# A change to a kernel

A Trainium2 kernel in Tile. Each change is traced through the code before it is run; then its result is given, and at the end why.

## The inputs

The reference program's inputs, by name, type and shape:

~~~text
x: float32 [16, 256, 28, 28]
L0_conv_centroids1: float32 [256, 16, 9]
L0_conv_wsub1: float32 [256, 9, 256]
L0_conv_bn1_gamma: float32 [256]
L0_conv_bn1_beta: float32 [256]
L0_conv_bn1_mean: float32 [256]
L0_conv_bn1_var: float32 [256]
L0_conv_centroids2: float32 [256, 16, 9]
L0_conv_wsub2: float32 [256, 9, 256]
L0_conv_bn2_gamma: float32 [256]
L0_conv_bn2_beta: float32 [256]
L0_conv_bn2_mean: float32 [256]
L0_conv_bn2_var: float32 [256]
L0_conv_se_w1: float32 [256, 16]
L0_conv_se_b1: float32 [16]
L0_conv_se_w2: float32 [16, 256]
L0_conv_se_b2: float32 [256]
~~~

## The kernel

This version passes the check below. Parts that the changes do not touch are left out, as marked.

~~~python
from contextlib import ExitStack
import concourse.bass as bass
import concourse.tile as tile
from concourse import mybir
from concourse.masks import make_block_diagonal
from concourse._compat import with_exitstack
F32 = mybir.dt.float32
I32 = mybir.dt.int32
U32 = mybir.dt.uint32
AF = mybir.ActivationFunctionType
ALU = mybir.AluOpType
AX = mybir.AxisListType
PSUM = bass.MemoryType.PSUM
DRAM = bass.MemoryType.DRAM
P = 128
# ... lines 16 to 19 left out
RT = 14
N = RT * W
PTW = RT * PW
K = 16
S = 9
NS = 9
NST = 18
# ... lines 27 to 31 left out
MAPC = 7
HROW = NPAD - 1
# ... lines 34 to 42 stand in the diff
    (5, "A11", 0, KO), (6, "S1", 0, KO[:7]), (7, "S1", 0, KO[7:]), (8, "S3", 1, KO), (9, "S2", 0, KO),
    (10, "S4", 2, KO), (11, "A12", 3, KO), (12, "A22", 0, KO),
)
ROLES = {
    ("lg", 0): (0, 1), "nb": 2, ("lg", 1): (3, 0), ("lg", 2): (2, 3), "na": (0, 1, 2, 3), ("lg", 3): (0, 1),
    "acc": (1, 2), "small": (0, 1),
}
EARLY = {
    ("lg", 0): ((0, 1), (2, 3), (0, 1), (2, 3)), ("nb", 0): 0, ("na", 0): (1, 0, 2, 3),
    ("lg", 1): ((1, 2), (3, 1), (2, 3), (0, 3)), ("nb", 1): 2, ("na", 1): (1, 0, 3, 2),
    ("lg", 2): ((1, 0), (3, 1), (3, 2), (1, 0)), ("nb", 2): 3, ("na", 2): (0, 2, 3, 1),
    ("lg", 3): ((2, 1), (0, 2), (0, 2), (2, 1)), ("lg", 4): ((0, 3), (3, 0), (2, 3), (0, 1)),
    "acc": {4: 0, 6: 1, 7: 3}, "small": {4: 1},
}
# ... lines 57 to 62 stand in the diff
    g, j = h & 7, h >> 3
    return g >> 1, g & 1, j >> 2, j & 3
TAPS = ((0, 8, 6), (4, 12, 14), (2, 10, 1))
PIECES = ((0, 0), (0, 2), (2, 0), (1, 0), (2, 2), (1, 2))
def tap_row(s):
# ... lines 68 to 75 stand in the diff
    tc: tile.TileContext,
    x: bass.AP,
# ... lines 78 to 84 left out
    konst: bass.AP,
# ... lines 86 to 95 left out
):
    nc = tc.nc
    B, C, _ = x.shape
    NB = C // P
    RED = se_w1.shape[1]
    const = ctx.enter_context(tc.tile_pool(name="const", bufs=1))
    dram = ctx.enter_context(tc.tile_pool(name="dram", bufs=1, space=DRAM))
    small = ctx.enter_context(tc.tile_pool(name="small", bufs=2))
    p_ring = ctx.enter_context(tc.tile_pool(name="p_ring", bufs=1, space=PSUM))
    one = const.tile([P, 1], F32, name="one")
# ... lines 106 to 112 left out
    def fixed(u, kind):
        return None if u["step"] is None else EARLY.get((kind, u["step"] // 2))
    def banks(name, step=None, role=None, tag=None):
        if tag is not None:
            pass
        elif step is None:
            spin[0] = (spin[0] + 1) % 4
            tag = spin[0]
        else:
            tag = (role - step // 2) % 4
        return p_ring.tile([P, 2, 512], F32, tag=f"ps{tag}", name=name)
    def bank(name, step=None, role=None, tag=None):
        return banks(name, step, role, tag)[:, 0, :]
    def after(u, n):
        return None if u["step"] is None else u["step"] + n
# ... lines 128 to 131 left out
    home1.append(dram.tile([C, 2, HROW], F32, name="home1_x"))
    home2.append(dram.tile([C, 2, HROW], F32, name="home2_x"))
# ... lines 134 to 136 left out
    d_sk = dram.tile([C, S * K], F32, name="d_sk")
    d_ks = dram.tile([C, S * K], F32, name="d_ks")
    d_wa = dram.tile([2 * C, 4 * C], F32, name="d_wa")
    d_wb = dram.tile([C, C], F32, name="d_wb")
    d_ws = {n: dram.tile([P, NS, P], F32, name=f"d_w{n}") for n in ("S1", "S2", "S3", "S4")}
    d_sc = dram.tile([1, C], F32, name="d_sc")
    d_h0 = dram.tile([C, NPAD], F32, name="d_h0")
# ... lines 144 to 150 stand in the diff
        return pts[i].rearrange("p s n -> p (s n)")[:, n0 : n0 + n]
# ... lines 152 to 166 left out
    wts = {}
    def load_wd(l, hh, eng=None):
        t = wpool.tile([P, 4, 4, 32], F32, tag=f"wd{hh}", name=f"wd{hh}")
        src = wd1 if l is None else d_wd[l]
        (eng or nc.sync).dma_start(t.rearrange("p a b c -> p (a b c)"), src[:, 512 * hh : 512 * hh + 512])
        wts["wd", hh] = t
    def load_cw(l, hh, eng=None, which="ba"):
        for n, src in (("cwb", cwb1 if l == 0 else d_cwb), ("cwa", cwa1 if l == 0 else d_cwa)):
# ... lines 175 to 182 left out
    def load_w(l, n, eng=None):
        hh, o = SLOTS[n]
# ... lines 185 to 191 left out
    def load_s(n):
# ... lines 193 to 198 left out
        (nc.gpsimd if n in ("S2", "S4") else nc.vector).tensor_tensor(wl[n], wl[a], wl[b], op)
# ... lines 200 to 212 left out
    first = io.tile([P, 1568], F32, tag="pb", name="first")
# ... lines 214 to 225 left out
        for first, step in RAW:
# ... lines 227 to 229 left out
    nc.scalar.activation(pts[1].rearrange("p s n -> p (s n)"), one.to_broadcast([P, 8 * PTW]), AF.Copy)
# ... lines 231 to 238 left out
    load_cw(0, 0, which="b")
# ... lines 240 to 246 stand in the diff
    ones_b = kst[:, 176:304].rearrange("p (m n) -> p m n", m=4)
    hpads = [io.tile([P, NPAD], F32, tag="pc", name="hpad", bufs=4) for _ in range(NB)]
    xpads = [io.tile([P, NPAD], F32, tag="pc", name="xpad", bufs=4) for _ in range(NB)]
    qs = {
        "pair": [const.tile([P, 2, N], F32, name=f"qp{i}") for i in range(NQ["pair"])],
        "one": [const.tile([P, N], F32, name=f"qo{i}") for i in range(NQ["one"])],
    }
    nc.gpsimd.tensor_scalar(gmat, gmat, 1.0 / 8.0, None, op0=ALU.mult)
# ... lines 255 to 260 left out
        nc.gpsimd.tensor_scalar(t, src, eps, None, op0=ALU.add)
# ... lines 262 to 266 left out
    def setup_bn():
        nc.vector.tensor_scalar_mul(nb2_sb, vecs[:, :, 8], -1.0)
        for l in range(2):
# ... lines 270 to 275 left out
            nc.vector.tensor_sub(sh, be, sh)
# ... lines 277 to 283 stand in the diff
        return sq
    def center_add(wf, c0, w, sq, step=None):
        ps = small_bank("sqp", step)
        nc.tensor.matmul(ps[:, :w], lhsT=nhalf_sb, rhs=sq[:, :w], start=True, stop=True)
        nc.vector.tensor_add(wf[:, c0 : c0 + w], wf[:, c0 : c0 + w], ps[:, :w])
    def center_sum(wf, n):
        nc.vector.tensor_reduce(cst[:, : n // K], wf.rearrange("p (g k) -> p g k", k=K), axis=AX.X, op=ALU.add)
        nc.scalar.activation(cst[:, : n // K], cst[:, : n // K], AF.Copy, scale=1.0 / K)
# ... lines 292 to 296 left out
        for c0 in range(0, n, 256):
# ... lines 298 to 314 left out
    def mean_off(hh, c0, c1, mid=None):
# ... lines 316 to 328 left out
    def tap_scale(hh, h, n=8, eng=None):
# ... lines 330 to 342 left out
    def gn_stats(b, k):
        if k == 0:
            gst[b] = (
                small.tile([P, NB, 2, 6], F32, name="gn_st"),
                small.tile([P, NB, 2], F32, name="gn_mv"),
# ... lines 348 to 378 left out
    def raw_means(k):
        ps = raws.pop(("ps", k))
        m2 = piece(16)
# ... lines 382 to 403 left out
        nc.vector.tensor_tensor(ms, ps[:, 16:32], raws["m2", 0], ALU.mult)
# ... lines 405 to 414 left out
        nc.gpsimd.tensor_tensor(ms, raws["m2", k], sc, ALU.mult)
# ... lines 416 to 423 left out
    def border(u, p):
        v = flat(u["pt", p]).rearrange("p (s r w) -> p s r w", s=8, w=W)
        tm, t = raws["term", u["hh"]], u["t"]
        first = u["hh"] == 0 and t == 0 and p == 0
# ... lines 428 to 431 left out
        row = v[:, :, (RT - 1) * t, :]
# ... lines 433 to 491 left out
    def patches(u, p):
# ... lines 493 to 496 left out
        for dy, dx in PIECES:
            step = 16 if dx else 8
# ... lines 499 to 504 left out
    def side(u, p, n):
        if early(u):
            return flat(u["pt", p])[:, N * n : N * n + N].rearrange("p (r w) -> p r w", w=W)
        return u["pt", p][:, n, :].rearrange("p (r w) -> p r w", w=PW)[:, :, :W]
    def logits(u, mm):
        bs = []
# ... lines 511 to 524 left out
    def exps(u, mm):
# ... lines 526 to 529 left out
    def wide_copy(u, mm):
# ... lines 531 to 534 left out
    def wide_turn(u, mm):
        z = io.tile([P, 4 * N], F32, tag="pb", name="z")
        nc.vector.transpose(z, u["e", mm].rearrange("p i n -> p (i n)"))
        u["z", mm] = z
    def wide_max(u, mm):
# ... lines 540 to 544 left out
    def wide_sub(u, mm):
        z, mx = u["z", mm]
        zk = z.rearrange("p (g k) -> p g k", k=K)
        nc.gpsimd.tensor_tensor(zk, zk, mx.unsqueeze(2).to_broadcast([P, N // 4, K]), ALU.subtract)
    def wide_back(u, mm):
        z, _ = u.pop(("z", mm))
        nc.vector.transpose(u["e", mm].rearrange("p i n -> p (i n)"), z)
# ... lines 552 to 570 stand in the diff
            es = u["e", mm]
            for i in range(4):
                for r in range(2):
                    nc.tensor.matmul(
                        bs[32 * i : 32 * i + 32, r, :N],
                        lhsT=wts["cwb", u["hh"]][64 * r : 64 * r + 64, mm, i, :],
                        rhs=es[64 * r : 64 * r + 64, i, :],
                        start=(mm == 0), stop=(mm == 3),
                    )
        u["nb"] = bs
    def split_r(u):
        u["r"] = rpool.tile([P, N], F32, tag="r", name="r")
        nc.scalar.activation(u["r"], u["nb"][:, 0, :N], AF.Identity, bias=zero, scale=m_hi)
    def join_r(u):
# ... lines 585 to 588 left out
    def split_q(u):
        q = qs["one"][u["qi", 4]]
        nc.scalar.activation(q, u["nb"][:, 0, :N], AF.Identity, bias=zero, scale=m_lo)
        u["q", 8] = q
    def join_q(u):
        q = u["q", 8]
        nc.vector.scalar_tensor_tensor(q, u.pop("nb")[:, 1, :N], m_hi, q, op0=ALU.mult, op1=ALU.add)
    def recip_dve(u):
        nc.vector.reciprocal(u["r"], u["r"])
# ... lines 598 to 605 stand in the diff
            nc.vector.stream_shuffle(rb, u["r"], mask_of(8))
        else:
            rb = rpool.tile([P, 2, N], F32, tag="rb", name="rb", bufs=4)
            for r in range(2):
                nc.vector.stream_shuffle(rb[:, r, :], u["r"], mask_of(2 * mm + r))
        u["rb", mm] = rb
    def pair(u, mm):
        return qs["pair"][u["qi", mm]]
    def scale_q(u, mm):
        q = u["q", 8] if mm == 4 else pair(u, mm)
        nc.gpsimd.tensor_tensor(q, q, u.pop(("rb", mm)), ALU.mult)
    def copy_a(u, mm):
# ... lines 618 to 623 stand in the diff
            u["q", 2 * mm + r] = pair(u, mm)[:, r, :]
        nc.vector.tensor_mul(pair(u, mm), u.pop(("na", mm))[:, :, :N], rb)
# ... lines 626 to 632 stand in the diff
                start=first and n == 0, stop=last and n == len(ks) - 1,
            )
    def mix(out_u, mm, in0, in1):
        if mm == 4:
            nc.gpsimd.tensor_tensor(out_u["q", 8], in0["q", 8], in1["q", 8], ALU.subtract)
        else:
            nc.gpsimd.tensor_tensor(pair(out_u, mm), pair(in0, mm), pair(in1, mm), ALU.subtract)
# ... lines 640 to 653 left out
    def acc_copy(l, b, dst, key):
        nc.scalar.copy(place(l, b, dst), acc_of(l, key))
        accs.pop(key)
    def acc_add(l, b, dst, key, other=(), op=ALU.add, pop=True):
# ... lines 658 to 664 left out
    def reg_add(l, b, dst, a0, a1):
        nc.gpsimd.tensor_tensor(place(l, b, dst), place(l, b, a0), place(l, b, a1), ALU.add)
    def norm_out(l, b, o, t, src=None):
        sc, sh = bn[l]
        r = region(l, b, o, t)
        src = r if src is None else src
# ... lines 671 to 679 left out
    def norm_both(b, o):
# ... lines 681 to 688 left out
    def to_home2(b, o, r, src=None):
# ... lines 690 to 701 left out
    def code_spread(o):
# ... lines 703 to 707 left out
        nc.vector.tensor_reduce(csum[:, NB + o : NB + o + 1], c2[:, : S * K], axis=AX.X, op=ALU.min)
        nc.vector.tensor_reduce(mean, g, axis=AX.X, op=ALU.add)
        nc.vector.tensor_scalar_mul(mean, mean, 1.0 / K)
        nc.vector.tensor_sub(d, g, mean.unsqueeze(2).to_broadcast([P, S, K]))
        nc.vector.tensor_scalar_max(c2[:, 256 : 256 + S * K], c2[:, 256 : 256 + S * K], 0.0)
        pk = small.tile([P, K], F32, name="pk")
        nc.vector.tensor_reduce(
            pk, c2[:, 256 : 256 + S * K].rearrange("p (s k) -> p k s", k=K), axis=AX.X, op=ALU.add
        )
        nc.vector.tensor_reduce(posn[:, o : o + 1], pk, axis=AX.X, op=ALU.max)
# ... lines 718 to 724 stand in the diff
        idx["turned", o] = turned
    def rank_keep(o):
        nc.sync.dma_start(view(d_sc, o * P, [[32, 4], [1, 32]]), idx["turned", o][::32, :])
    def h0_keep(o):
        nc.sync.dma_start(d_h0[o * P : (o + 1) * P, :], hpads[o])
    def rank_row():
        row = io.tile([P, 1568], F32, tag="pb", name="row")
        nc.sync.dma_start(row[:, :C], view(d_sc, 0, [[0, P], [1, C]]))
        nc.sync.dma_start(row[:, C : 3 * C], before)
        idx["row"] = row
    def rank_make(o):
        row = idx["row"]
# ... lines 737 to 742 left out
    def rank_sum(o):
# ... lines 744 to 816 left out
    def prep_keep(dst):
        nc.sync.dma_start(dst, pw.pop("st")[:, 512:1536])
    def prep_cw0():
        st = stage()
        for g in range(8):
            nc.sync.dma_start(
                st[16 * g : 16 * g + 16, : 32 * S].rearrange("p (g s) -> p g s", s=S),
                view(d_ks, g * 32 * S * K, [[S, K], [S * K, 32], [1, S]]),
            )
    def prep_cwa():
# ... lines 827 to 834 stand in the diff
        src = st[:, : 32 * S].rearrange("p (m i s) -> p m i s", i=4, s=S)
        f = st[:, 512:1536].rearrange("p (m i n) -> p m i n", i=4, n=32)
        for m in range(2 * part, 2 * part + 2):
            nc.gpsimd.tensor_copy(f[:, m], m_b[:, m % 4, :].unsqueeze(1).to_broadcast([P, 4, 32]))
            nc.gpsimd.tensor_mul(f[:, m], f[:, m], src[:, m, :, 8:9].to_broadcast([P, 4, 32]))
            nc.gpsimd.tensor_add(f[:, m], f[:, m], ones_b[:, m % 4, :].unsqueeze(1).to_broadcast([P, 4, 32]))
    def sums_of():
        return {w: pw["st"][:, 3 * P * i : 3 * P * i + 3 * P] for i, w in enumerate(("A11", "A21", "A12", "A22"))}
    def sums_load(k0):
# ... lines 844 to 853 left out
    def sums_make():
        f = sums_of()
        for dst, a, b, op in (
            ("A22", "A21", "A22", ALU.add), ("A21", "A11", "A21", ALU.subtract),
            ("A11", "A22", "A11", ALU.subtract), ("A12", "A12", "A11", ALU.subtract),
        ):
            nc.gpsimd.tensor_tensor(f[dst], f[a], f[b], op)
    def sums_put(k0):
# ... lines 862 to 866 left out
    def se_hidden(b, step=None, tag=None):
# ... lines 868 to 878 left out
    def se_gate(b, step=None, tag=None):
# ... lines 880 to 892 left out
        nc.scalar.activation(y, y, AF.Copy, scale=se[b][:, k : k + 1])
    def finish_norm(b, k):
# ... lines 895 to 903 left out
    def finish_sum(b, k):
# ... lines 905 to 907 left out
    def finish_relu(b, k):
        nc.scalar.activation(ys[b, k], ys[b, k], AF.Relu)
    def finish_add(b, k):
# ... lines 911 to 967 left out
    def norm_ahead(b, o, dst=None):
        sc, sh = bn[1]
        src = region(1, b, o, 0)
# ... lines 971 to 999 left out
    def store(b, k, dst=None, eng=None):
# ... lines 1001 to 1007 left out
    def flags():
# ... lines 1009 to 1014 left out
        nc.vector.tensor_scalar(csum[:, NB:], csum[:, NB:], -1.0, None, op0=ALU.mult)
# ... lines 1016 to 1019 left out
    def flag_sum():
        ps = bank("flp", tag=2)[:, :1]
        nc.tensor.matmul(ps[0:1], lhsT=fl[:, 3:4], rhs=fl[:, 0:1], start=True, stop=True)
        nc.vector.tensor_copy(fi, ps[0:1])
# ... lines 1024 to 1029 stand in the diff
    for l in range(2):
        for b in range(B):
            for r, (hh, t) in enumerate(BLOCKS):
# ... lines 1033 to 1054 stand in the diff
                at(*(QUEUE[2 * j + p]), raw, u, p) if j else None
                at(*BORDER[2 * j + p], border, u, p)
            else:
# ... lines 1058 to 1074 stand in the diff
        at(g, 1.05, split_r, u)
        at(g, 1.2 if j > 1 else 1.055, join_r, u)
        at(g, 1.25, recip_dve, u)
# ... lines 1078 to 1085 stand in the diff
                if j == 1:
                    at(4, (0.815, 0.835, 0.847, 0.847)[i], spread, u, mm)
                else:
                    at(*((g - 1, 2.05 if i == 4 - len(kept) and j > 1 else 1.4 + 0.01 * i) if j else (2, 0.14)), spread, u, mm)
                at(g, 1.04 + 0.001 * i, scale_a, u, mm)
        for mm in (4, *kept):
            at(g, 1.2, spread, u, mm)
            at(*((g, 1.3) if j != 1 else (5, 0.06)), scale_q, u, mm)
    def open_last(n):
        accs[n, 12], accs[n, 13] = bank("acc", tag=2), bank("acc", tag=3)
    for l in range(2):
        for b in range(B):
# ... lines 1098 to 1107 stand in the diff
                elif n == 2 * B - 1 and c in (9, 10):
                    at(g + c, 2.0, product, (n, c), us[r], w, ks, tag=c - 9)
                elif n == 2 * B - 1 and c == 12:
                    at(g + c, 1.99, open_last, n)
# ... lines 1112 to 1133 stand in the diff
                for k in KO:
                    at(g + 9, 1.5, total_act, us[0], k)
                for mm in (1, 2, 3, 4):
                    at(g + 9, 1.5, total_dve, us[3], mm)
                at(g + 10, 0.02, total_dve, us[3], 0)
# ... lines 1139 to 1155 left out
                at(g + 12, 0.04, finish_ahead, b)
                for h in range(2):
# ... lines 1158 to 1184 stand in the diff
                        at(*(((g + 1, 1.5) if b == 1 else (g, 0.3)) if b else (4, 0.14)), gn_stats, b + 1, q)
                    at(*((g + 1, 2.1) if b else (4, 0.825)), gn_mean, b + 1, step=g + 1 if b else 4)
                    at(*((g + 3, 2.1) if b else (4, 0.845)), gn_var, b + 1, step=g + 3 if b else 4)
# ... lines 1188 to 1190 left out
            else:
                last = b == B - 1
# ... lines 1193 to 1201 stand in the diff
                        if near:
                            at(*((g + 19, 1.95) if q else (g + 18, 0.35)), gate_wide, b, q)
                            at(*((g + 19, 1.965) if q else (g + 18, 0.36)), finish_wide, b, q)
# ... lines 1205 to 1214 stand in the diff
    at(0, 1.55, load_w, 0, "A11")
    at(0, 1.56, load_cw, 0, 1)
    at(3, 1.65, load_w, 0, "S3")
    at(3, 1.65, load_w, 0, "A22")
    at(6, 1.55, load_w, 0, "A12")
    for c, sub, m in ((5, 0.3, "S1"), (7, 1.96, "S3"), (7, 2.65, "S2"), (8, 1.96, "S4")):
        at(c, sub, combine, m)
    for hh in range(2):
        at(6, 2.7, keep_wd, hh)
# ... lines 1224 to 1233 stand in the diff
        at(24 + 4 * o, 0.1 if o else 0.6, h0_load, o)
        for r in range(2):
# ... lines 1236 to 1256 left out
        at((84, 84, 91, 92)[part], (0.5, 1.5, 2.3, 1.5)[part], prep_cwb, part)
# ... lines 1258 to 1278 stand in the diff
        nc.scalar.activation(t.rearrange("p s n -> p (s n)"), one.to_broadcast([P, 8 * PTW]), AF.Copy)
    raw_stats(0)
    raw_mean(0, bank("gnp", tag=0))
    raw_dev(0)
    sq_sum(0, 0, bank("sqp", tag=1)[:, :256])
    ps = bank("gnq", tag=3)
    raw_root(ps)
    sq_sum(0, 1, bank("sqp", tag=2)[:, :256])
# ... lines 1287 to 1301 left out
    def later():
        b = banks("sqp", tag=1)
        raw_mean(1, b[:, 0, :])
        for h in range(2):
            sq_sum(1, h, b[:, 1, 256 * h : 256 * h + 256])
        raw_dev(1)
        raw_means(1)
        for h in range(2):
            sq_add(1, h)
        mean_off(1, 0, 512, lambda: raw_sum(1))
# ... lines 1312 to 1330 left out
    for key in sorted(jobs):
# ... lines 1332 to 1334 left out
    with tc.If(rv > 0):
        with tc.For_i(0, B, 1) as it:
# ... lines 1337 to 1350 left out
            for l in range(2):
# ... lines 1352 to 1357 left out
                for t2 in range(2):
                    us = []
                    for hh in range(2):
# ... lines 1361 to 1364 left out
                        for mm in range(4):
# ... lines 1366 to 1371 left out
                            wide_max(u, mm)
                            wide_sub(u, mm)
                            wide_back(u, mm)
                            wide_exp(u, mm)
                        num_b(u)
                        split_r(u)
                        join_r(u)
                        split_q(u)
                        join_q(u)
# ... lines 1381 to 1390 stand in the diff
                            product("g", us[hh], names[hh], range(NS), hh == 0, hh == 1)
                        norm_out(l, B, o, t2, acc_of(l, "g"))
                        accs.pop("g")
                if l == 0:
                    for o in range(NB):
                        for r in range(2):
                            to_home2(B, o, r)
            se_hidden(B)
            se_gate(B)
# ... lines 1400 to 1405 left out
_NAMES = ("L0_conv_centroids", "L0_conv_wsub")
def _lay_out(inputs):
# ... lines 1408 to 1412 left out
    cent, wsub = f(_NAMES[0] + "1"), f(_NAMES[1] + "1")
    wd = np.zeros((P, 8, 4, 32), np.float32)
    cwa = np.zeros((P, 8, 4, 32), np.float32)
    cwb = np.zeros((P, 8, 4, 32), np.float32)
    ws = np.zeros((P, NST, ch), np.float32)
    ids = np.zeros((ch, MAPC), np.uint32)
    konst = np.zeros((P, 304), np.float32)
# ... lines 1420 to 1426 stand in the diff
            wd[32 * i + 16 * a + tap_row(s), m, c, 16 * a : 16 * a + 16] = cent[c0][:, s]
# ... lines 1428 to 1439 stand in the diff
    hot = np.zeros((P, 28), np.float32)
    pad = np.zeros((ch, H + 2, W + 2), np.float32)
    pad[:, 1 : H + 1, 1 : W + 1] = x[0]
    p0 = np.zeros((2, 2, 2, 72, 8, RT, W), np.float32)
    for p in range(P):
        dy, dx = divmod(rows[p % 16], 3) if p % 16 in rows else (1, 1)
# ... lines 1446 to 1452 left out
        for hh in range(2):
# ... lines 1454 to 1458 left out
        konst[p, 0] = p % 32 < 16
        konst[p, 1] = p % 32 >= 16
# ... lines 1461 to 1471 left out
    cent, wsub = f(_NAMES[0] + "2"), f(_NAMES[1] + "2")
# ... lines 1473 to 1480 left out
    arrays["in_vec"] = np.stack([f(n).reshape(-1, P).T for n in names], axis=2)
# ... lines 1482 to 1486 left out
def kernel(**inputs):
    import concourse.bacc as _bacc
# ... lines 1489 to 1495 stand in the diff
    args.append(nc.dram_tensor("out_0_dram", flat, _mybir.dt.float32, kind="ExternalOutput").ap())
# ... lines 1497 to 1500 left out
~~~

## The check

Each version is built for the chip and then run in the instruction-level simulator with its race detector on. The run must end, and the outputs must be finite and agree with the reference within bounds. A version can fail by a data race, a semaphore race, a deadlock, NaN or inf, wrong values, a read of memory that it has not written, or a refusal by the build. The simulator fills memory that was never written with NaN and refuses most reads of bytes that still belong to an earlier tile. Tile gives a tile its slot at its first write; tiles of one tag take their slots in the order in which the code first writes them, while other ready work may be reordered; a deadlock over slots is found when the kernel is built.

## Change 1, to the kernel above

~~~diff
--- before.py
+++ after.py
@@ -34,9 +34,19 @@
 NPT = 2
 FILL = 1120
 RAW = ((0, 2), (1, 16))
-NQ = {"pair": 12, "one": 4}
+NQ = {"pair": 14, "one": 4}
 KO = (2, 3, 4, 5, 6, 7, 8, 0, 1)
+KO_LANE = (2, 3, 6, 7, 0, 1, 4, 5, 8)
 SLOT_MM = (1, 0, 2, 3)
+LANE_STEPS = range(10, 252)
+LANE_BLOCKS = range(5, 126)
+LANE_SUMS = range(4, 125)
+LANE_TAGS = (
+    {"aS": 1, "x": 2, "n": 0, "aT": 3, "bT": 1, "z": 2, "bS": 3, "acc": 1},
+    {"aS": 3, "x": 2, "n": 0, "aT": 1, "bT": 3, "z": 2, "bS": 1, "acc": 3},
+)
+SUM_LANE, TAP_LANE = "anmopb", "xyabzw"
+SUM_ORDER = (1, 2, 3, 0)
 BLOCKS = ((0, 0), (0, 1), (1, 1), (1, 0))
 SLOTS = {"A11": (0, 0), "A12": (1, 0), "S3": (0, 1), "A22": (1, 1), "S1": None, "S2": None, "S4": None}
 PRODUCTS = (
@@ -57,6 +67,8 @@
 TURN = {(1, 2): (2, 0.9), (2, 2): (4, 0.9), (2, 3): (4, 1.035), (3, 0): (5, 1.27), (3, 1): (5, 1.32), (3, 2): (7, 1.3), (3, 3): (7, 1.35)}
 LAST = {0: (12, 2.05), 1: (8, 2.05), 2: (10, 2.05), 3: (11, 2.9)}
 ORDER = (4, 0, 1, 2, 3)
+ORDER_LANE = (2, 0, 3, 1, 4)
+MIX_LANE = (1, 3, 0, 2, 4)
 QUEUE = (None, None, (-0.9, 0.0), (-0.4, 0.0), (0, 1.5), (1, 1.5), (4, 0.35), (5, 1.5))
 BORDER = ((-0.5, 0.0), (-0.3, 0.0), (1, 0.5), (1, 0.98), (2, 0.5), (3, 1.5), (4, 0.82), (6, 2.72))
 def digits(h):
@@ -68,8 +80,9 @@
     return TAPS[s // 3][s % 3]
 BIAS_ROW = 11
 def rows_of(m, c, a):
-    r, c4, mm = c >> 1, 2 * (c & 1) + a, m & 3
-    return r, c4, mm, 16 * r + 4 * mm + c4, 16 * (1 - r) + 4 * mm + c4
+    r, n4, mm = c >> 1, 2 * (c & 1) + a, m & 3
+    x, c4 = 2 * (mm >> 1) + (c & 1), 2 * (mm & 1) + a
+    return r, c4, mm, x, 16 * r + 4 * mm + n4, 16 * (1 - r) + 4 * mm + n4
 @with_exitstack
 def kernel_body(
     ctx: ExitStack,
@@ -144,7 +157,7 @@
     nc.scalar.preload_act_table_set("natural_log_exp_and_others")
     io = ctx.enter_context(tc.tile_pool(name="io", bufs=1))
     wpool = ctx.enter_context(tc.tile_pool(name="wpool", bufs=1))
-    epool = ctx.enter_context(tc.tile_pool(name="epool", bufs=7))
+    epool = ctx.enter_context(tc.tile_pool(name="epool", bufs=8))
     rpool = ctx.enter_context(tc.tile_pool(name="rpool", bufs=2))
     xs = {}
     def spare_of(n0, n, i=0):
@@ -240,7 +253,6 @@
     kst = load(konst, "kst")
     load_cw(0, 0, which="a")
     m_lo, m_hi, zero = kst[:, 0:1], kst[:, 1:2], kst[:, 2:3]
-    m_cw = kst[:, 3:7]
     m_wd = kst[:, 7:9]
     kbias = kst[:, 16:48]
     m_b = kst[:, 48:176].rearrange("p (m n) -> p m n", m=4)
@@ -277,7 +289,9 @@
             bn.append((sc, sh))
     cst = const.tile([P, 64], F32, name="cst")
     def small_bank(name, step, tag=None):
-        return bank(name, step, step and ROLES["small"][step % 2], EARLY["small"].get(step) if tag is None else tag)
+        if tag is None:
+            tag = LANE_TAGS[1]["n"] if step in LANE_STEPS else EARLY["small"].get(step)
+        return bank(name, step, step and ROLES["small"][step % 2], tag)
     def center_sq(wf, c0, w, eng=None):
         sq = rpool.tile([P, N], F32, tag="r", name="sq")
         (eng or nc.vector).tensor_mul(sq[:, :w], wf[:, c0 : c0 + w], wf[:, c0 : c0 + w])
@@ -552,19 +566,97 @@
     def wide_exp(u, mm):
         eg = u["e", mm].rearrange("p i n -> p (i n)")
         nc.scalar.activation(eg, eg, AF.Exp, scale=2.0)
-    def num_a(u, mm):
-        slot, tags = SLOT_MM.index(mm), fixed(u, "na")
-        bs = banks("na", after(u, 2), ROLES["na"][slot], tags and tags[slot])
-        es = u["e", mm]
-        for i in range(4):
-            for r in range(2):
+    def num_a(u, m2):
+        tags = fixed(u, "na")
+        for slot in (2 * m2, 2 * m2 + 1):
+            u["na", SLOT_MM[slot]] = banks("na", after(u, 2), ROLES["na"][slot], tags and tags[slot])
+        for h in range(2):
+            for lane in range(2):
+                lane_na(u, 2 * m2 + lane, h)
+    def lane_na(u, x, h):
+        mm, lane = 2 * (x >> 1) + h, x & 1
+        for row in (lane, lane + 2):
+            for i in range(4):
                 nc.tensor.matmul(
-                    bs[32 * i : 32 * i + 32, r, :N],
-                    lhsT=wts["cwa", u["hh"]][64 * r : 64 * r + 64, mm, i, :],
-                    rhs=es[64 * r : 64 * r + 64, i, :],
+                    u["na", x][32 * i : 32 * i + 32, row >> 1, :N],
+                    lhsT=wts["cwa", u["hh"]][32 * row : 32 * row + 32, mm, i, :],
+                    rhs=u["e", mm][32 * row : 32 * row + 32, i, :],
+                    start=(h == 0), stop=(h == 1),
+                )
+    def lane_nb(u, mm, lane, first, last):
+        for row in (lane, lane + 2):
+            for i in range(4):
+                nc.tensor.matmul(
+                    u["nb"][32 * i : 32 * i + 32, row >> 1, :N],
+                    lhsT=wts["cwb", u["hh"]][32 * row : 32 * row + 32, mm, i, :],
+                    rhs=u["e", mm][32 * row : 32 * row + 32, i, :],
+                    start=first, stop=last,
+                )
+    def lane_lg(u, mm, lane, tag):
+        t = banks("lg", tag=tag)
+        for i in (lane, lane + 2):
+            for c in range(4):
+                nc.tensor.matmul(
+                    t[32 * c : 32 * c + 32, i >> 1, :N].rearrange("p (r w) -> p r w", w=W),
+                    lhsT=wts["wd", u["hh"]][32 * i : 32 * i + 32, mm, c, :],
+                    rhs=side(u, mm // 2, 4 * (mm % 2) + c)[32 * i : 32 * i + 32],
                     start=True, stop=True,
                 )
-        u["na", mm] = bs
+        u["lg", mm, lane] = t
+    def lane_exp(u, mm, lane):
+        if ("e", mm) not in u:
+            u["e", mm] = epool.tile([P, 4, N], F32, tag="e", name="e")
+        dst, src = u["e", mm][:, lane::2, :], u.pop(("lg", mm, lane))[:, :, :N]
+        if is_wide(u) and mm == 0:
+            nc.scalar.copy(dst, src)
+        else:
+            nc.scalar.activation(dst, src, AF.Exp, scale=2.0)
+    def is_wide(u):
+        return u["l"] == 1 and u["hh"] == 0
+    def stage_of(s):
+        p, odd = divmod(s, 2)
+        tags = LANE_TAGS[odd]
+        lg = blocks[p]
+        nb = blocks[p - 1] if p - 1 in LANE_SUMS else None
+        na = blocks[p - 2 + odd] if p - 2 + odd in LANE_SUMS else None
+        wide = is_wide(lg)
+        mms = (2 * odd, 2 * odd + 1)
+        taps = 1 - odd
+        def unit(tok, lane, who):
+            if tok in "ab":
+                lane_lg(lg, mms["ab".index(tok)], lane, tags[tok + who])
+            elif tok in "xyzw" and na:
+                x = taps + 2 * ("xyzw".index(tok) >> 1)
+                if tok in "xz":
+                    na["na", x] = banks("na", tag=tags[tok])
+                lane_na(na, x, "xyzw".index(tok) & 1)
+            elif tok in "nmop" and nb:
+                if not odd and tok == "n":
+                    nb["nb"] = banks("nb", tag=tags["n"])
+                lane_nb(nb, SUM_ORDER["nmop".index(tok)], lane, not odd and tok == "n", odd == 1 and tok == "p")
+        def slot(k):
+            unit(SUM_LANE[k], odd, "S")
+            unit(TAP_LANE[k], 1 - odd, "T")
+        slot(0)
+        slot(1)
+        lane_exp(lg, mms[0], odd)
+        slot(2)
+        if na:
+            (scale_a if not odd else copy_a if wide else copy_dve)(na, taps)
+        slot(3)
+        lane_exp(lg, mms[0], 1 - odd)
+        if wide and not odd:
+            wide_turn(lg, 0)
+        if na and not odd:
+            spread(na, 3)
+        slot(4)
+        lane_exp(lg, mms[1], 1 - odd)
+        slot(5)
+        if odd and nb:
+            split_r(nb)
+        lane_exp(lg, mms[1], odd)
+        if na:
+            (copy_a if odd else scale_a)(na, taps + 2)
     def num_b(u):
         bs = banks("nb", after(u, 2), ROLES["nb"], fixed(u, "nb"))
         for mm in range(4):
@@ -598,8 +690,8 @@
     def mask_of(k):
         if k == 8:
             return [(xx + 16) % 32 for xx in range(32)]
-        mm, r = divmod(k, 2)
-        return [16 * (1 - r) + 4 * mm + (xx >> 3) for xx in range(32)]
+        x, r = divmod(k, 2)
+        return [16 * (1 - r) + 4 * (2 * (x >> 1) + (xx >> 4)) + 2 * (x & 1) + (xx >> 3 & 1) for xx in range(32)]
     def spread(u, mm):
         if mm == 4:
             rb = rpool.tile([P, N], F32, tag="rb1", name="rb1", bufs=1)
@@ -618,6 +710,10 @@
         for r in range(2):
             u["q", 2 * mm + r] = pair(u, mm)[:, r, :]
         nc.scalar.copy(pair(u, mm), u.pop(("na", mm))[:, :, :N])
+    def copy_dve(u, mm):
+        for r in range(2):
+            u["q", 2 * mm + r] = pair(u, mm)[:, r, :]
+        nc.vector.tensor_copy(pair(u, mm), u.pop(("na", mm))[:, :, :N])
     def scale_a(u, mm):
         rb = u.pop(("rb", mm))
         for r in range(2):
@@ -626,7 +722,9 @@
     accs = {}
     def product(key, us, w, ks, first=True, last=True, step=None, cols=(0, N), tag=None):
         if first and key not in accs:
-            accs[key] = bank("acc", step, step and ROLES["acc"][step % 2], EARLY["acc"].get(step) if tag is None else tag)
+            if tag is None:
+                tag = LANE_TAGS[step % 2]["acc"] if step in LANE_STEPS else EARLY["acc"].get(step)
+            accs[key] = bank("acc", step, step and ROLES["acc"][step % 2], tag)
         for n, k in enumerate(ks):
             nc.tensor.matmul(
                 accs[key][:, : cols[1] - cols[0]], lhsT=wl[w][:, k, :], rhs=us["q", k][:, cols[0] : cols[1]],
@@ -718,7 +816,7 @@
     def rank_score(o):
         nc.vector.tensor_reduce(score[:, o : o + 1], hpads[o], axis=AX.X, op=ALU.max)
         nc.vector.tensor_scalar_mul(score[:, o : o + 1], score[:, o : o + 1], posn[:, o : o + 1])
-        wide = small.tile([P, 32], F32, name="score_w")
+        wide = small.tile([P, 32], F32, name="score_w", bufs=1)
         nc.vector.tensor_copy(wide, score[:, o : o + 1].to_broadcast([P, 32]))
         turned = small.tile([P, 32], F32, name="score_t")
         nc.vector.transpose(turned, wide)
@@ -827,8 +925,14 @@
         st = pw["st"]
         src = st[:, : 32 * S].rearrange("p (g s) -> p g s", s=S)
         f = st[:, 512:1536].rearrange("p (g n) -> p g n", n=32)
-        for c in range(4):
-            nc.vector.tensor_scalar(f[:, :, 8 * c : 8 * c + 8], src[:, :, 0:8], m_cw[:, c : c + 1], None, op0=ALU.mult)
+        src = src.rearrange("p (m h i) s -> p h m i s", h=2, i=4)
+        f = f.rearrange("p (m h i) n -> p h m i n", h=2, i=4)
+        for h in range(2):
+            for c in range(4):
+                nc.vector.tensor_scalar(
+                    f[:, h, :, :, 8 * c : 8 * c + 8], src[:, h, :, :, 0:8],
+                    m_wd[:, c & 1 : (c & 1) + 1] if c >> 1 == h else zero, None, op0=ALU.mult,
+                )
         nc.sync.dma_start(d_cwa, st[:, 512:1536])
     def prep_cwb(part):
         st = pw["st"]
@@ -1024,6 +1128,8 @@
     jobs = {}
     def at(cl, sub, f, *a, **kw):
         jobs.setdefault((cl, sub), []).append((f, a, kw))
+    def later(n):
+        return int(0 < n < 2 * B - 1)
     def wide_next(j):
         return j + 1 < len(blocks) and blocks[j + 1]["l"] == 1 and blocks[j + 1]["hh"] == 0
     blocks = []
@@ -1033,22 +1139,56 @@
                 blocks.append({"l": l, "b": b, "t": t, "hh": hh, "r": r, "step": 2 * len(blocks)})
     homes = []
     for j, u in enumerate(blocks):
-        gi, g = 8 * (j // 4), 2 * j
+        n, g = j // 4, 2 * j
         for mm in range(5):
             kind = "one" if mm == 4 else "pair"
-            t = g + 1 + (j > 2) if mm == 4 else g + 2 + (j > 1)
-            homes.append(((t, 1.0), 1, j, mm, kind))
-            homes.append(((gi + LAST[u["r"]][0], LAST[u["r"]][1] + 0.01 * ORDER[mm]), 0, j, mm, kind))
+            t = (g + 1 + (j > 2) if mm == 4 else g + 2 + (j > 1)), 1.0
+            if j in LANE_SUMS:
+                t = (g + 3, 1.0) if mm == 4 else (g + 3 + mm % 2, 0.2)
+            homes.append((t, 1, j, mm, kind))
+            c, sub = LAST[u["r"]]
+            late = later(n) or (n == 0 and c == 12)
+            order = ORDER if n in (0, 2 * B - 1) else ORDER_LANE
+            homes.append(((8 * n + c + late, sub + 0.01 * order[mm]), 0, j, mm, kind))
     free = {kind: list(range(n)) for kind, n in NQ.items()}
     for _, alloc, j, mm, kind in sorted(homes):
         if alloc:
             blocks[j]["qi", mm] = free[kind].pop(0)
         else:
             free[kind].append(blocks[j]["qi", mm])
+    for step in LANE_STEPS:
+        at(step, 0.2, stage_of, step)
+    def mix_all(n, mms, c, sub, out_u, in0, in1):
+        for mm in mms:
+            at(8 * n + c, sub, mix, out_u, mm, in0, in1)
+    def lane_scales(j):
+        n, r = divmod(j, 4)
+        us, c = blocks[4 * n : 4 * n + 4], 4 + 2 * r
+        for k, mm in enumerate(MIX_LANE):
+            sub = 2.5 + 0.01 * k + 0.01 * (k > 1)
+            if k == 3 and wide_at(j + 2):
+                c += 1
+            if k >= 3 and wide_at(j + 2):
+                sub = 0.3 + 0.01 * k
+            if mm not in (1, 3):
+                at(8 * n + c, sub, scale_q, us[r], mm)
+            if later(n) and r in (1, 2):
+                at(8 * n + c, sub + 0.005, mix, us[r - 1], mm, us[r], us[r - 1])
+    def wide_at(j):
+        return j in LANE_BLOCKS and is_wide(blocks[j])
+    def wide_jobs(g, u):
+        at(g, 1.1, wide_max, u, 0)
+        at(g, 2.52, wide_sub, u, 0)
+        at(g + 1, 0.31, wide_back, u, 0)
+        at(g + 1, 0.32, wide_exp, u, 0)
+    def num_rest(u):
+        for x in (1, 3):
+            u["na", x] = banks("na", after(u, 2), ROLES["na"][x])
+            for h in range(2):
+                lane_na(u, x, h)
     for j, u in enumerate(blocks):
         g = 2 * j
         u["w"] = j
-        wide = u["l"] == 1 and u["hh"] == 0
         for p in range(2):
             u["pt", p] = alts[p] if j == 1 else pts[p]
             if j < 4:
@@ -1058,17 +1198,29 @@
                 at(g + p - NPT, 1.5, patches, u, p)
             for q in range(2):
                 mm = 2 * p + q
+                if j in LANE_BLOCKS:
+                    continue
                 cl, sub = TURN.get((j, mm), (g + p, 0.1 + (0.2 * q if j < 3 else q)))
                 at(cl, sub, logits, u, mm)
-                if wide and mm == 0:
-                    at(g, 0.12, wide_copy, u, mm)
-                    at(g, 0.9, wide_turn, u, mm)
-                    at(g, 1.38, wide_max, u, mm)
-                    at(g, 1.39, wide_sub, u, mm)
-                    at(g + 1, 1.22, wide_back, u, mm)
-                    at(g + 1, 1.89, wide_exp, u, mm)
-                else:
-                    at(cl, 1.06 if (cl, sub) == (4, 1.035) else sub + 0.01, exps, u, mm)
+                at(cl, 1.06 if (cl, sub) == (4, 1.035) else sub + 0.01, exps, u, mm)
+        if wide_at(j):
+            wide_jobs(g, u)
+        if j in LANE_SUMS:
+            at(g + 3, 1.2, join_r, u)
+            at(g + 3, 1.25, recip_dve, u)
+            at(g + 3, 1.26, spread, u, 1)
+            at(g + 3, 1.3, split_q, u)
+            at(g + 3, 1.35, join_q, u)
+            at(g + 4, 1.2, spread, u, 0)
+            for mm in (2, 4):
+                at(*((g + 5, 0.3) if wide_at(j + 2) else (g + 4, 1.2)), spread, u, mm)
+            lane_scales(j)
+            if g + 4 not in LANE_STEPS:
+                at(g + 4, 0.05, spread, u, 3)
+                at(g + 4, 0.9, num_rest, u)
+                for mm in (1, 3):
+                    at(g + 4, 0.91, scale_a, u, mm)
+            continue
         kept = () if j == 1 else SLOT_MM[1 : 4 if wide_next(j) or j == 0 else 2 : 2]
         g = 2 * j + 1 + (j > 2)
         at(g, 1.0, num_b, u)
@@ -1078,8 +1230,9 @@
         at(*((g, 1.3) if j > 1 else (g + 1, 0.12)), split_q, u)
         at(*((g, 1.35) if j > 1 else (g + 1, 0.13)), join_q, u)
         g = 2 * j + 2 + (j > 1)
+        for m2 in range(2):
+            at(g, 1.0 + 0.02 * m2, num_a, u, m2)
         for i, mm in enumerate(SLOT_MM):
-            at(g, 1.0 + 0.01 * i, num_a, u, mm)
             if mm in kept:
                 at(g, 1.05, copy_a, u, mm)
             else:
@@ -1098,10 +1251,18 @@
             n = l * B + b
             g = 8 * n
             us = blocks[4 * n : 4 * n + 4]
+            late = later(n)
             for c, w, r, ks in PRODUCTS:
+                if late:
+                    ks = KO_LANE if len(ks) == NS else KO_LANE[:7] if c == 6 else KO_LANE[7:]
                 if g + c == 5:
                     for sub, k0, k1 in ((0.8, 0, 5), (0.82, 5, 7), (0.84, 7, 9)):
                         at(4, sub, product, (n, c), us[r], w, ks[k0:k1], k0 == 0, k1 == 9, step=4)
+                elif n == 0 and c == 12:
+                    at(12, 2.0, product, (n, 12), us[r], w, ks[:5], step=12)
+                    at(13, 2.0, product, (n, 13), us[r], w, ks[5:], step=13)
+                elif n == 2 * B - 1 and c == 5:
+                    at(g + c, 2.01, product, (n, c), us[r], w, ks, tag=1)
                 elif n == 2 * B - 1 and c == 11:
                     for sub, k0, k1 in ((1.95, 0, 5), (1.97, 5, 7), (1.99, 7, 9)):
                         at(g + c, sub, product, (n, c), us[r], w, ks[k0:k1], k0 == 0, k1 == 9, tag=0)
@@ -1112,22 +1273,27 @@
                     for h in range(2):
                         at(g + c, 2.0 + 0.02 * h, product, (n, 12 + h), us[r], w, ks, cols=(N // 2 * h, N // 2 * h + N // 2))
                 else:
-                    at(g + c, 1.32 if g + c == 7 else 2.0, product, (n, c), us[r], w, ks, step=g + c)
-            for mm in (1, 2, 3, 4, 0):
-                at(g + 5, 2.5 if n else {4: 0.07, 0: 0.09}.get(mm, 0.05), mix, us[0], mm, us[1], us[0])
-                at(g + 7, 1.35 if mm in (4, 0) else 1.25, mix, us[1], mm, us[2], us[1])
-                at(g + 8, 1.37 if mm == 1 else 1.4, mix, us[0], mm, us[2], us[0])
-                at(g + 10, 1.4 if mm == 1 else 1.41, mix, us[0], mm, us[0], us[3])
+                    at(g + c + late, 1.32 if g + c == 7 else 2.0, product, (n, c), us[r], w, ks, step=g + c + late)
+            if late:
+                mix_all(n, MIX_LANE, 9, 1.4, us[0], us[2], us[0])
+                mix_all(n, MIX_LANE, 11, 1.41, us[0], us[0], us[3])
+            else:
+                for mm in (1, 2, 3, 4, 0):
+                    at(g + 5, 2.5 if n else {4: 0.07, 0: 0.09}.get(mm, 0.05), mix, us[0], mm, us[1], us[0])
+                    at(g + 7, 1.35 if mm in (4, 0) else 1.25, mix, us[1], mm, us[2], us[1])
+                    at(g + 8, 1.37 if mm == 1 else 1.4, mix, us[0], mm, us[2], us[0])
+                    at(g + 10, 1.4 if mm == 1 else 1.41, mix, us[0], mm, us[0], us[3])
+            e = g + late
             c11, c12, c21, c22 = (0, 0), (0, 1), (1, 0), (1, 1)
-            at(*((g + 6, 0.0) if n else (4, 0.85)), acc_copy, l, b, c11, (n, 5))
-            at(g + 6, 2.02, acc_copy, l, b, None, (n, 6))
-            at(*((g + 8, 0.0) if n else (7, 1.36)), acc_add, l, b, None, (n, 7))
-            at(g + 8, 2.02, acc_add, l, b, c21, (n, 8), c11)
-            at(g + 10, 0.0, acc_add, l, b, c22, (n, 9), c11, pop=False)
-            at(g + 10, 0.01, acc_add, l, b, c21, (n, 9))
-            at(g + 10, 0.05, reg_add, l, b, c12, c22, None)
-            at(g + 10, 0.06, reg_add, l, b, c22, c21, None)
-            at(g + 10, 2.02, acc_add, l, b, c12, (n, 10))
+            at(*((e + 6, 0.0) if n else (4, 0.85)), acc_copy, l, b, c11, (n, 5))
+            at(e + 6, 2.02, acc_copy, l, b, None, (n, 6))
+            at(*((e + 8, 0.0) if n else (7, 1.36)), acc_add, l, b, None, (n, 7))
+            at(e + 8, 2.02, acc_add, l, b, c21, (n, 8), c11)
+            at(e + 10, 0.0, acc_add, l, b, c22, (n, 9), c11, pop=False)
+            at(e + 10, 0.01, acc_add, l, b, c21, (n, 9))
+            at(e + 10, 0.05, reg_add, l, b, c12, c22, None)
+            at(e + 10, 0.06, reg_add, l, b, c22, c21, None)
+            at(e + 10, 2.02, acc_add, l, b, c12, (n, 10))
             if n == 2 * B - 1:
                 at(g + 8, 1.92, turn_sign)
                 at(g + 8, 1.93, norm_ahead, b, 0, ahead())
@@ -1158,27 +1324,29 @@
                     at(g + 12, 2.01 + 0.02 * h, finish_last, b, (n, 12 + h), N // 2 * h, N // 2 * h + N // 2)
                     at(g + 12, 2.01 + 0.02 * h, store_part, b, 1, N // 2 * h, N // 2 * h + N // 2)
             else:
-                at(g + 12, 0.0, acc_add, l, b, c11, (n, 11))
-                at(g + 12, 2.02, acc_add, l, b, c21, (n, 12), op=ALU.subtract)
+                at(e + 12, 0.0, acc_add, l, b, c11, (n, 11))
+                at(e + 12, 2.02, acc_add, l, b, c21, (n, 12), op=ALU.subtract)
+                if n == 0:
+                    at(13, 2.02, acc_add, l, b, c21, (n, 13), op=ALU.subtract)
             if l == 0:
-                at(g + 11, 1.9, norm_out, l, b, *c12)
-                at(g + 11, 1.91, norm_out, l, b, *c22)
-                at(g + 12, 0.05, norm_out, l, b, *c11)
-                at(g + 13, 1.06, norm_out, l, b, *c21)
+                at(e + 11, 1.9, norm_out, l, b, *c12)
+                at(e + 11, 1.91, norm_out, l, b, *c22)
+                at(e + 12, 0.05, norm_out, l, b, *c11)
+                at(e + 13 + (n == 0), 1.06, norm_out, l, b, *c21)
             elif b == B - 1:
                 pass
             else:
                 for o in range(NB):
-                    at(g + 12 + o, 1.9, norm_both, b, o)
+                    at(e + 12 + o, 1.9, norm_both, b, o)
             if l == 0:
                 for o in range(2):
                     if b == 0:
-                        at(g + 13, 1.9, rank_score, o)
-                        at(g + 13, 1.91, rank_keep, o)
-                        at(g + 12 + 2 * o, 0.65 if o else 1.93, h0_keep, o)
+                        at(g + 14, 1.9, rank_score, o)
+                        at(g + 14, 1.91, rank_keep, o)
+                        at(g + 12 + 3 * o, 0.65 if o else 1.93, h0_keep, o)
                     else:
                         for r in range(2):
-                            at(g + 12 + o + (o and r), (0.06, 1.97)[r] if o == 0 else (1.805, 2.9)[r], to_home2, b, o, r)
+                            at(e + 12 + o + (o and r), (0.06, 1.97)[r] if o == 0 else (1.805, 2.9)[r], to_home2, b, o, r)
                 if b + 1 < B:
                     at(*(((8, 1.6) if b == 1 else (g - 2, 2.6)) if b else (1, 1.6)), load_x, b + 1)
                     for q in range(NB):
@@ -1193,9 +1361,9 @@
                 near = b == B - 2
                 at(*((g + 7, 0.6) if last else (g + 13, 2.6)), load_x, b, last)
                 for q in range(NB):
-                    at(*((g + 8, 1.9) if last else (g + (16 if near else 19), 1.9)), finish_norm, b, q)
+                    at(*((g + 8, 1.9) if last else (g + (16 if near else 20), 1.9)), finish_norm, b, q)
                 if not last:
-                    at(g + 14, 2.1, se_hidden, b, g + 14)
+                    at(*((g + 14, 2.1) if near else (g + 15, 2.1)), se_hidden, b, g + (14 if near else 15))
                     at(g + 17, 2.1, se_gate, b, g + 17, 2 if near else None)
                     at(g + 18, 0.3, se_recip, b)
                     for q in range(NB):
@@ -1205,10 +1373,10 @@
                             at(*((g + 19, 1.965) if q else (g + 18, 0.36)), store, b, q)
                             continue
                         at(g + 18, 1.9, finish_gate, b, q)
-                        at(g + 20, 0.05, finish_sum, b, q)
-                        at(g + 20, 1.9, finish_relu, b, q)
-                        at(g + 20, 2.2, finish_add, b, q)
-                        at(g + 20, 2.25, store, b, q)
+                        at(g + 21, 0.05, finish_sum, b, q)
+                        at(g + 21, 1.9, finish_relu, b, q)
+                        at(g + 21, 2.2, finish_add, b, q)
+                        at(g + 21, 2.25, store, b, q)
                 if b == B - 1:
                     at(g + 11, 1.962, flags)
                     at(g + 11, 1.985, flag_sum)
@@ -1224,10 +1392,10 @@
     for o in range(2):
         at(11 + o, 0.5 if o else 1.9, code_spread, o)
     at(8, 1.65, code_load)
-    at(14, 0.7, rank_row)
+    at(15, 0.7, rank_row)
     for o in range(2):
-        at(14, 2.95, rank_make, o)
-        at(16, 0.2, rank_sum, o)
+        at(15, 2.95, rank_make, o)
+        at(16, 1.5, rank_sum, o)
         at(17, 1.9, rank_look, o)
     for o in range(2):
         at(18, 2.7, rank_cols, o)
@@ -1258,21 +1426,21 @@
     at(92, 2.7, prep_keep, d_cwb)
     at(92, 2.3, load_se)
     for n in range(3):
-        at(96 + 8 * n, 2.6, sums_load, 3 * n)
-        at(97 + 8 * n, 1.9, sums_make)
-        at(98 + 8 * n, 2.6, sums_put, 3 * n)
+        at(100 + 8 * n, 2.6, sums_load, 3 * n)
+        at(101 + 8 * n, 1.9, sums_make)
+        at(102 + 8 * n, 2.6, sums_put, 3 * n)
     g = 8 * B
     at(g - 2, 0.4, load_wd, 1, 0)
     at(g, 0.4, load_wd, 1, 1)
     at(g, 2.2, load_cw, 1, 0)
     at(g + 2, 2.2, load_cw, 1, 1)
     at(g - 2, 2.2, load_w, 1, "A11")
-    at(g, 0.6, load_s, "S1")
-    at(g + 1, 0.6, load_s, "S3")
-    at(g + 2, 0.6, load_s, "S2")
-    at(g + 3, 0.6, load_s, "S4")
-    at(g + 4, 0.6, load_w, 1, "A12")
-    at(g + 5, 0.6, load_w, 1, "A22")
+    at(g + 1, 0.6, load_s, "S1")
+    at(g + 2, 0.6, load_s, "S3")
+    at(g + 3, 0.6, load_s, "S2")
+    at(g + 4, 0.6, load_s, "S4")
+    at(g + 5, 0.6, load_w, 1, "A12")
+    at(g + 6, 0.6, load_w, 1, "A22")
     sq_act(0, 0)
     sq_act(0, 1)
     for t in alts:
@@ -1381,10 +1549,11 @@
                         recip_dve(u)
                         spread(u, 4)
                         scale_q(u, 4)
-                        for mm in range(4):
-                            spread(u, mm)
-                            num_a(u, mm)
-                            scale_a(u, mm)
+                        for m2 in range(2):
+                            num_a(u, m2)
+                            for x2 in (2 * m2, 2 * m2 + 1):
+                                spread(u, x2)
+                                scale_a(u, x2)
                     for o in range(2):
                         names = ("A11", "A12") if o == 0 else ("S3", "A22")
                         for hh in range(2):
@@ -1420,7 +1589,7 @@
     before = np.zeros((P, 2, ch), np.float32)
     for c0 in range(ch):
         i, a, m, c = digits(c0)
-        r, c4, mm, rn, rs = rows_of(m, c, a)
+        r, c4, mm, x4, rn, rs = rows_of(m, c, a)
         hh = m >> 2
         ka = slice(32 * c + 16 * a, 32 * c + 16 * a + 16)
         for s in range(S):
@@ -1428,12 +1597,11 @@
         cwa[ka, m, i, 8 * c4 : 8 * c4 + 8] = cent[c0][:, :8]
         cwb[ka, m, i, rn] = cent[c0][:, 8]
         cwb[ka, m, i, rs] = 1.0
-        ws[32 * i + 8 * c4 : 32 * i + 8 * c4 + 8, NS * hh + 2 * mm + r] = wsub[c0, :8]
+        ws[32 * i + 8 * c4 : 32 * i + 8 * c4 + 8, NS * hh + 2 * x4 + r] = wsub[c0, :8]
         ws[32 * i + rn, NS * hh + 8] = wsub[c0, 8]
-        konst[ka, 3 + c4] = 1.0
         konst[ka, 48 + 32 * mm + rn] = 1.0
         konst[ka, 176 + 32 * mm + rs] = 1.0
-        wa = (2 * m + r) * 16 + 4 * i + c4
+        wa = (8 * hh + 2 * x4 + r) * 16 + 4 * i + c4
         ids[c0] = (c0, (2 * c + a) * 32 + 4 * m + i, 2 * wa, 2 * wa + 1, hh * P + 32 * i + rn, 2 * c0, 2 * c0 + 1)
     nhalf = np.zeros((P, P), np.float32)
     rows = {tap_row(s): s for s in range(S)}
@@ -1489,7 +1657,7 @@
     import concourse.tile as _tile
     from concourse import mybir as _mybir
     from concourse.bass_utils import run_bass_kernel_spmd as _run
-    nc = _bacc.Bacc("TRN2", target_bir_lowering=False, num_devices=1)
+    nc = _bacc.Bacc("TRN2", target_bir_lowering=False, num_devices=1, dynamic_dma_scratch_size=4096)
     arrays, shape = _lay_out(inputs)
     args = [nc.dram_tensor(n, a.shape, _mybir.dt.from_np(a.dtype), kind="ExternalInput").ap() for n, a in arrays.items()]
     flat = arrays["in_x"].shape
~~~

### Trace

1. Hunks in order.
 - Constants: `NQ` pair 12 to 14; lane tables, `LANE_TAGS`, orders.
 - `rows_of` returns six values; `epool` 7 to 8; `m_cw` dropped; `small_bank` uses tag 0 in `LANE_STEPS`.
 - `num_a` takes a pair; new `lane_*`, `stage_of`; new `mask_of`, `copy_dve`; `product` picks a lane tag.
 - `score_w` gets one buffer; `prep_cwa` builds with `m_wd` and `zero`.
 - Scheduling: `later(n)`, new homes, `lane_scales`, late products, shifted loads, stores and rank steps; image 0's last product split.
 - `_lay_out` moves `ws` and `wa` to `x4`; the DMA scratch becomes 4096.

2. Name check. Does the existing `def later():` break `later(n)`? It is in the same function but is defined further down. All calls of `later(n)`, including those in `lane_scales`, run in the planning loops before it. `stage_of` does not call it. Closed. `rows_of` is unpacked into six names at its printed caller.

3. PSUM tags in an even stage. Slot 0 writes aS in tag 1 and x in tag 2; slot 1 writes n in tag 0. `lane_exp(lg, mms[0], odd)` empties tag 1. Slot 2 puts aT in tag 3; `scale_a` empties tag 2. Slot 3 puts bT in tag 1, its earlier tile already read. The aT exp empties tag 3, slot 4 puts z in tag 2, the bT exp empties tag 1, and slot 5 puts bS in tag 3. The accumulator takes tag 1 at 2.0. Its reader is at 2.02 or at 0.0 of the next step, before that step's 0.2 stage. The odd stage mirrors this with 1 and 3 exchanged. nb stays in tag 0 from even 0.2 to `join_q` at odd 1.35; printed small-bank uses at 17, g+15 and g+17 are odd steps at 2.1. No slot cycle here.

4. Row tiles in one bank. The Trainium skill's PSUM page says different row tiles must not write one bank at the same time. `lane_na` and `lane_lg` put rows `lane` and `lane+2` in banks 0 and 1, so each bank sees one row tile. In nb, lane 0 writes bank 0 in the even stage and lane 1 in the odd stage. Between them stand slot 5, the full-height product and the odd slot 0. The TensorE page gives matmuls completing in program order, and the full-height product uses every row group, including those of the earlier lane. That pair is separated in this code order. The nb start flag is set only for even 'n', on rows 0 and 2, one per bank and quadrant; lane 1 adds afterwards. `lane_na` starts at h=0 and adds at h=1. Flags close.

5. e slots. At step 2p, blocks p-2 and p-1 hold 8 tiles, all the slots. Can e[p,0] be written after slot 1? The tokens x and y run x=1 with mm 0 and 1 of p-2; x=0 ran a step earlier and nb is done. So two slots are free by then. The tokens z and w free mm 2 and 3 before the odd stage. Eight suffices exactly. First trip: step 10 has na None and only block 4 live. Last: at 252, `exps` of block 126 waits for a slot that `num_rest` (0.9) frees through x=1. That x=1 bank is role 1, step 250: (1-125)%4 = 0, which nb left at 251. The x=1 matmuls do not need the exp, so no cycle is seen, though the helper line giving the logits' banks is left out.

6. q pool. For a middle n, in steps relative to 8n: r0 allocates at 3 and 4, r1 at 5 and 6, r2 at 7 and 8 (12 live), r3's two at 9 (14). r1 is freed at 9, 2.05 (10). At 10: 12; at 11 the next r0 gives 14; r2 is freed (10); 12: 12, r3 freed 8; 13: 10, r0 freed 6; 14: 8. The peak is 14 against 14. "one": at 9 four, at 11 four, at 13 three. Start: step 9 holds r0, r2 and r3, 12 pairs. End: 253 holds 12 with block 125. No empty pop.

7. Mix order for late n. A11 reads us0 at 6, 2.0; us0 is mixed at 6, 2.505 after it; S1 reads at 7 and 8; us1 is mixed at 8, 2.505; us0 at 9, 1.4; S3 reads us1 at 9, 2.0; S2 at 10; us0 again at 11, 1.41; A22 at 13. With a wide block two ahead, mm 2 and 4 of r2 go to 9 at 0.33 and 0.34, still before 1.4, and r3's to 11, before 1.41. Their `spread` is at g+5, 0.3, earlier. mm 1 and 3 are already scaled by `scale_a`, and `scale_q` skips them. The r3 product comes at 12. Values agree.

8. Index map. In `lane_na`, row c with c&1 = lane of x, mm = 2*(x>>1)+h, output group c4 = 2h+a. `rows_of` gives the same x and c4. `mask_of` reads 16(1-r)+4mm+2(c&1)+a, with h = xx>>4 and a = xx>>3&1, which is rs. `ws` and `wa` use 2*x4+r, the k of `u["q", 2 * mm + r]`. Consistent.

9. `prep_cwa`. m splits into (m, h) with h = mm&1; column group c is kept when c>>1 == h, masked by a = c&1. Is `m_wd` one on all 16 rows of its half? Its filling lines are left out; that cannot be settled. The operands are fp32 SBUF views with three free dims, and zero groups are written explicitly, so no old bytes are kept.

10. Weight replacement. `load_cw(1,0)` at 128, 2.2: the last old use is block 61, na at 126. `load_cw(1,1)` at 130, 2.2: block 63's na is at 130, 0.2. S1 reloads at 129, 0.6 after its product at 128, 2.0; S3, S2, S4, A12 and A22 each follow by one step. Block 64's sums begin at 130. Order holds.

11. Edge of images. Step 253 carries n=30's last product, role 2: (2-126)%4 = 0, and n=31's first in explicit tag 1, read at 254, 0.0. Different tags. `norm_both` of n=30 o=0 at 253, 1.9 precedes the 254, 0.0 copy into c11. For n=0, the split halves at 12 and 13 use tags 1 and 3; c21 is normalised at 14, 1.06, `rank_score` at 14, 1.9, the row at 15. Closed.

12. Space. With `wide_turn` giving 4N = 1568 columns, N = 392. Pairs add 6272 bytes and e adds 6272; score_w saves 128: +12416. Scratch of 16 KiB cut to 4 KiB frees 12288, so the net is about +128. The total cannot be formed. Whether 4096 suffices for every GpSimd descriptor ring rests on left-out DMAs.

13. Weighing. No printed line gives a cycle, wrong index or premature reuse. Open points are space, the scratch ring and `m_wd`. The riskiest new access is the write of e[p,0] into the eighth slot; it closes on y finishing x=1 in slot 1. The forecast is a pass.

Verdict before the run: it passes the check (chance of passing: 70 in 100).

### Result

The version passed the check. It also gave the right result on a Trainium2 chip.

## Why change 1 passed

A near version failed with a data race:

~~~text
PsumBankConflict: PSUM bank conflict (core 0): PE WRITE(nb_1454) and the earlier PE WRITE(nb_1454) both use PSUM bank 0, partitions 0-31, and nothing orders them: the earlier instruction is PE instruction #776 and engine PE is only synchronized with PE instructions through #767. PSUM collision: two Tensor Engine matmuls from different row tiles (stationary operands at SBUF partitions 0 and 32, tiling mode 32x32) write the same PSUM bank quadrant (partitions 0-31 and 0-31) without ordering. The PE array runs different row tiles of one tiling mode concurrently; on trn2 this is NRT error 1004 (PSUM_COLLISION) at 4 or more fp32 columns per matmul and silently wrong sums at 1-2 columns.
[cut]
~~~

From that version to this one (the hunks that bear on the fault; 8 others are left out):

~~~diff
--- before.py
+++ after.py
@@ -43,8 +43,9 @@
 LANE_SUMS = range(4, 125)
 LANE_TAGS = (
-    {"aL": 1, "xF": 2, "n": 0, "aF": 3, "bL": 1, "xL": 2, "bF": 3, "acc": 1},
-    {"aL": 3, "xF": 2, "n": 0, "aF": 1, "bL": 3, "xL": 2, "bF": 1, "acc": 3},
+    {"aS": 1, "x": 2, "n": 0, "aT": 3, "bT": 1, "z": 2, "bS": 3, "acc": 1},
+    {"aS": 3, "x": 2, "n": 0, "aT": 1, "bT": 3, "z": 2, "bS": 1, "acc": 3},
 )
-LANE_ORDER = ("anmbxy", "xyanmb")
+SUM_LANE, TAP_LANE = "anmopb", "xyabzw"
+SUM_ORDER = (1, 2, 3, 0)
 BLOCKS = ((0, 0), (0, 1), (1, 1), (1, 0))
 SLOTS = {"A11": (0, 0), "A12": (1, 0), "S3": (0, 1), "A22": (1, 1), "S1": None, "S2": None, "S4": None}
@@ -616,45 +617,45 @@
         p, odd = divmod(s, 2)
         tags = LANE_TAGS[odd]
-        lg = blocks[p] if p in LANE_BLOCKS else None
+        lg = blocks[p]
         nb = blocks[p - 1] if p - 1 in LANE_SUMS else None
         na = blocks[p - 2 + odd] if p - 2 + odd in LANE_SUMS else None
+        wide = is_wide(lg)
         mms = (2 * odd, 2 * odd + 1)
-        sums = (3, 0) if odd else (1, 2)
-        m2 = 1 - odd
-        def unit(tok, lane):
-            who = "LF"[lane]
+        taps = 1 - odd
+        def unit(tok, lane, who):
             if tok in "ab":
                 lane_lg(lg, mms["ab".index(tok)], lane, tags[tok + who])
-            elif tok in "xy" and na:
-                x = 2 * m2 + lane
-                if tok == "x":
-                    na["na", x] = banks("na", tag=tags["x" + who])
-                lane_na(na, x, "xy".index(tok))
-            elif tok in "nm":
-                first = not odd and lane == 0 and tok == "n"
-                if first:
+            elif tok in "xyzw" and na:
+                x = taps + 2 * ("xyzw".index(tok) >> 1)
+                if tok in "xz":
+                    na["na", x] = banks("na", tag=tags[tok])
+                lane_na(na, x, "xyzw".index(tok) & 1)
+            elif tok in "nmop" and nb:
+                if not odd and tok == "n":
                     nb["nb"] = banks("nb", tag=tags["n"])
-                lane_nb(nb, sums["nm".index(tok)], lane, first, odd == 1 and lane == 1 and tok == "m")
+                lane_nb(nb, SUM_ORDER["nmop".index(tok)], lane, not odd and tok == "n", odd == 1 and tok == "p")
         def slot(k):
-            for lane in range(2):
-                unit(LANE_ORDER[lane][k], lane)
+            unit(SUM_LANE[k], odd, "S")
+            unit(TAP_LANE[k], 1 - odd, "T")
         slot(0)
         slot(1)
-        lane_exp(lg, mms[0], 0)
+        lane_exp(lg, mms[0], odd)
         slot(2)
         if na:
-            (copy_dve if odd else scale_a)(na, 2 * m2 + 1)
-            if not odd:
-                spread(na, 2)
+            (scale_a if not odd else copy_a if wide else copy_dve)(na, taps)
         slot(3)
-        lane_exp(lg, mms[0], 1)
+        lane_exp(lg, mms[0], 1 - odd)
+        if wide and not odd:
+            wide_turn(lg, 0)
+        if na and not odd:
+            spread(na, 3)
         slot(4)
-        lane_exp(lg, mms[1], 0)
+        lane_exp(lg, mms[1], 1 - odd)
         slot(5)
-        if odd:
+        if odd and nb:
             split_r(nb)
-        lane_exp(lg, mms[1], 1)
+        lane_exp(lg, mms[1], odd)
         if na:
-            (copy_a if odd else scale_a)(na, 2 * m2)
+            (copy_a if odd else scale_a)(na, taps + 2)
     def num_b(u):
         bs = banks("nb", after(u, 2), ROLES["nb"], fixed(u, "nb"))
~~~

The change could most easily have broken in `lane_nb`: rows `lane` and `lane + 2` put both lanes into the same nb banks and quadrants.

The near version's `LANE_ORDER = ("anmbxy", "xyanmb")` ran both lanes in one stage. Lane 0's `n`, `m` filled slots 1 and 2, and lane 1's `n`, `m` slots 3 and 4. The message names stationary partitions 0 and 32, bank 0, and PE synchronized only through #767 against #776. The likely pair is a lane 0 sum and lane 1's first sum; the message does not give their slots.

Here `unit(SUM_LANE[k], odd, "S")` gives lane 0 the even stage and lane 1 the odd one. Lane 0's `p` (slot 4) precedes its `bS` logits (slot 5, tag 3), which the last `lane_exp` reads. The odd stage opens with `aS`, also tag 3, so PE must wait for that ScalarE read before lane 1's `n` in slot 1. The TensorE page has matmuls complete in program order, so the wait also covers `p`.

Deciding rule, from the message and the PSUM page: different row tiles of one tiling mode may not write one bank quadrant unordered. That `aS` is the ordering wait is read from the code; no run isolates it.

The trace in hindsight. The forecast was right. Step 4 decided it: it found the exact pair, lane 0 then lane 1 in nb, and its split over two stages. Its closing reason is weaker than the code allows. It leaned on the product between stages, while the reuse of tag 3 from `bS` to `aS` gives a semaphore wait; the Trainium skill does not call a full-height product a fence.

Recounted and agreeing: the 14-pair peak and the four singles (step 6), the eight e slots (step 5), steps 126 to 134 for reloads (step 10), and +12416 against 12288 bytes (step 12).

Steps 9 and 12 left open the `m_wd` filling, total space and the 4096-byte scratch; the pass settles them for this run.

To carry over. When matmuls of different row tiles of one tiling mode accumulate into one PSUM bank and quadrant, check that a wait covering the earlier row tile's last matmul, or an explicit drain, stands before the other's first. Look for such a wait in a PSUM tag reuse whose earlier tile was written after that matmul and is read by another engine.
